# A change to a kernel

A Trainium2 kernel in raw Bass for eight cores. Each change is traced through the code before it is run; then its result is given, and at the end why.

## The inputs

The reference program's inputs, by name, type and shape, before any split over the cores:

~~~text
x: float32 [128, 32, 512]
itok_B_0_15: int32 [128]
itok_B_0_2: int32 [128]
L0_cond_weights: float32 [16, 32, 32]
L0_attn_w_qkv: float32 [6144, 512]
L0_attn_w_dense: float32 [512, 4096]
L0_cond2_W: float32 [512, 512]
L0_cond2_lora_A: float32 [5, 512, 32]
L0_cond2_lora_B_w: float32 [512, 32]
L0_ffn_qweight: int32 [512, 512]
L0_ffn_scale: float32 []
L0_ffn_zero_point: float32 []
L0_ffn_bias: float32 [512]
~~~

## The kernel

This version passes the check below. Parts that the changes do not touch are left out, as marked.

~~~python
from contextlib import ExitStack
import numpy as np
import concourse.bass as bass
from concourse import mybir
from concourse.alu_op_type import AluOpType as ALU
CORES = 8
P = 128
def build_program(nc, shapes):
    f32, f16, i32 = mybir.dt.float32, mybir.dt.float16, mybir.dt.int32
    ACT = mybir.ActivationFunctionType
    AX = mybir.AxisListType
    B, S, E, NCOND, NLAB, R, KV, G = shapes
    D = P
    TB = P // S
    TOK = B * S
    NT = TOK // P
    NC = E // P
    WT = G + 2 + NC
    VT, KT, QT, DT = 0, 1, 2, 2 + G
    PAIRS = WT // 2
    QKV_PAIRS = DT // 2
    GROUP = 6
    PROJ = G + 2
# ... lines 24 to 27 left out
    HL = ((0, 0), (0, 1), (1, 0))
# ... lines 29 to 31 left out
    x_cols = ext("x_cols", [P, NC, TOK])
    w_pairs = ext("w_pairs", [QKV_PAIRS, P, 2, E])
    w_qkv = ext("w_qkv", [KV - 1, P, DT, E])
# ... lines 35 to 42 left out
    out = nc.dram_tensor("out", [NC, P, TOK], f32, kind="ExternalOutput").ap()
# ... lines 44 to 46 left out
    with ctx:
# ... lines 48 to 51 left out
        tokens_memory = sb("tokens_memory", [P, DT, E])
        split_memory = sb("split_memory", [P, NC, E])
        WQ = [sb("WQ0", [P, DT, E]), sb("WQ1", [P, DT, E]), tokens_memory]
        WD = [sb("WD0", [P, NC, E]), sb("WD1", [P, NC, E]), split_memory]
        WS = [sb(f"WS{m}", [P, WT, 2, NC, P], f16) for m in range(2)]
        X2 = sb("X2", [P, NC, TOK])
        XN = tokens_memory[:, 0:NT, :]
        XB = XN.rearrange("p n e -> p (n e)").rearrange("p (c t) -> p c t", c=NC)
        CHL = sb("CHL", [P, 2, NC, TOK], f16)
        QHL = sb("QHL", [P, 2, B, G, S], f16)
        KHL = sb("KHL", [P, 2, B, S], f16)
        VHL = [sb(f"VHL{m}", [P, 2, NT, D], f16) for m in range(2)]
        PHL = sb("PHL", [P, 2, NT, G, S], f16)
        AHL = sb("AHL", [P, 2, G, TOK], f16)
        XHL = split_memory[:, :, :].rearrange("p c e -> p (c e)").bitcast(f16).rearrange("p (h c t) -> p h c t", h=2, c=NC)
# ... lines 67 to 76 left out
        FB = sb("FB", [P, NC, E])
        FQ = sb("FQ", [P, NC, E])
        fall = FQ[:, 0, :]
        M = sb("M", [P, NC, E])
        MHL = sb("MHL", [P, 2, NC, E], f16)
        LA = sb("LA", [P, NC, NLAB * R])
        LAHL = sb("LAHL", [P, 2, NC, NLAB * R], f16)
        LBN = PR[:, :, :].rearrange("p b s -> p (b s)").rearrange("p (c j) -> p c j", c=NC)
        LB = sb("LB", [P, E])
        BST = sb("BST", [P, E], f16)
        LOWM = sb("LOWM", [P, NT, NLAB, R])
        LOWF = sb("LOWF", [P, NT, R])
        LOWS = sb("LOWS", [P, NT, NJ, R], f16)
        LOWT = sb("LOWT", [P, TOK], f16)
        onehot = sb("onehot", [P, NT, NLAB])
        bias = sb("bias", [P, NC])
        fsc = cond[:, 2 * NT + 1:2 * NT + 3].bitcast(f32)
        mask = sb("mask", [P, S])
        ident = sb("ident", [P, P])
        ident16 = sb("ident16", [P, P], f16)
        xmaxs = sb("xmaxs", [P, 2])
        bounds = sb("bounds", [P, 8])
        gmax = [sb(f"gmax{m}", [P, GROUP]) for m in range(2)]
        gall = [sb(f"gall{m}", [P, P * GROUP]) for m in range(2)]
        wsc = [sb(f"wsc{j}", [P, 13]) for j in range(KV + 1)]
        wts = [sb(f"wts{j}", [P, 3]) for j in range(KV + 1)]
        fsum = sb("fsum", [P, 22])
        turn_in = [sb(f"turn_in{m}", [P, P]) for m in range(4)]
        turn_max = [sb(f"turn_max{m}", [P, 1]) for m in range(4)]
        turn_diag = [sb(f"turn_diag{m}", [P, 8]) for m in range(4)]
        ones = sb("ones", [P, P])
        xsc = sb("xsc", [P, 12])
        pP = [pb(f"pP{m}") for m in range(2)]
        pA = [pb(f"pA{m}") for m in range(2)]
        pD = [pb(f"pD{m}") for m in range(2)]
        pS = pb("pS")
        pT = pb("pT")
        pT16 = pT[:, :].bitcast(f16)
        pC = [*pP, pT, pS]
        pM = [*pA, *pD]
        pE = [pS, *pA, pT]
        pY = [*pP, *pA]
        pL = [pS, pD[1]]
        pTurn = [pT, pS, pS, pT]
        names = """wcond_in idx_in la_in lb_in bias_in xt_in out_done
            rows_ready pool_turn ident16_ready bd_clear bd_ready chain clear_done ones_ready
            xmax_ready cscale_ready c_done c_hi c_lo
            turn_ready turn_t turn_diag_ready turn_all turn_read
            group_max group_out group_in wscale_ready w1scale_ready d1scale_ready w0_hi w0_lo wq_hi wd_hi wq_scaled wd_scaled wq_lo wd_lo
            p_done p_hi p_lo s_done s_read s_sub exp_done p_full pr_hi pr_lo
            s_turned p_norm a_done a_hi a_lo d_done x2_done
            ffn_ready m_done m_copied f_part f_out f_in f_scaled m_hi m_lo onehot_ready
            x2_max x2_scaled x_hi x_lo xb_ready low_done low_sel low_full low_hi low_lo low_t lowt_copied
            y_done ot_ready""".split()
        s = {n: ctx.enter_context(nc.semaphore(n)) for n in names}
        gath_in = [ctx.enter_context(nc.semaphore(f"gath_in{n}")) for n in range(NT)]
        x_in = [ctx.enter_context(nc.semaphore(f"x_in{n}")) for n in range(2)]
        quant_in = [ctx.enter_context(nc.semaphore(f"quant_in{c}")) for c in range(NC)]
        base_in = [ctx.enter_context(nc.semaphore(f"base_in{c}")) for c in range(NC)]
        w_first = [ctx.enter_context(nc.semaphore(f"w_first{k}")) for k in range(QKV_PAIRS)]
        wq_in = [ctx.enter_context(nc.semaphore(f"wq_in{m}")) for m in range(3)]
        wd_in = [ctx.enter_context(nc.semaphore(f"wd_in{m}")) for m in range(3)]
        IDENT_TURN = 2
        out_parts = [(c, slice(0, TOK)) for c in range(NC - 1)] + [
            (NC - 1, slice(0, TOK // 2)), (NC - 1, slice(TOK // 2, TOK))]
        def pair32(i, k):
            if k < QKV_PAIRS:
                return WQ[i % 3][:, 2 * k:2 * k + 2, :]
            return WD[i % 3][:, 2 * k - DT:2 * k - DT + 2, :]
        def pair16(i, k, h):
            return WS[i % 2][:, 2 * k:2 * k + 2, h, :, :].rearrange("p r c d -> p r (c d)")
        def pair_scale(i, k):
            if k < QKV_PAIRS:
                return wts[i][:, min(k, 1):min(k, 1) + 1]
            return wts[i + 1][:, 2:3]
        def high_of_pair(i, k):
            if k >= QKV_PAIRS:
                return s["wd_hi"], i * (PAIRS - QKV_PAIRS) + k - QKV_PAIRS + 1
            return (s["w0_hi"], k + 1) if i == 0 else (s["wq_hi"], (i - 1) * QKV_PAIRS + k + 1)
        def scaled_pair(i, k):
            if k >= QKV_PAIRS:
                return s["wd_scaled"], i * (PAIRS - QKV_PAIRS) + k - QKV_PAIRS + 1
            return s["wq_scaled"], (i - 1) * QKV_PAIRS + k + 1
        def low_of_pair(i, k):
            if k >= QKV_PAIRS:
                return s["wd_lo"], i * (PAIRS - QKV_PAIRS) + k - QKV_PAIRS + 1
            return (s["w0_lo"], k + 1) if i == 0 else (s["wq_lo"], (i - 1) * QKV_PAIRS + k + 1)
        def group_parts(j):
            return sum((QKV_PAIRS if 1 < n < KV else 0) + (PAIRS - QKV_PAIRS if n != 2 else 0) for n in range(1, j + 1))
# ... lines 166 to 171 stand in the diff
        def chunked(ap):
            return ap.rearrange("p (c d) -> p c d", c=NC)
        block = ctx.enter_context(nc.Block())
        @block.sync
        def _(sp):
            def load_qkv(i):
                if i == 2:
                    sp.wait_ge(s["xmax_ready"], 2)
                    sp.wait_ge(s["c_done"], NT)
                if i >= 3:
                    sp.wait_ge(*low_of_pair(i - 3, QKV_PAIRS - 1))
                sp.dma_start(WQ[i % 3][:, :, :], w_qkv[i - 1]).then_inc(wq_in[i % 3], 16)
            def load_dense(i):
                if i >= 3:
                    sp.wait_ge(*low_of_pair(i - 3, PAIRS - 1))
                sp.dma_start(WD[i % 3][:, :, :], w_dense[i]).then_inc(wd_in[i % 3], 16)
            def load_fold(c):
                sp.dma_start(FQ[:, c, :].bitcast(i32), q_ffn[c]).then_inc(quant_in[c], 16)
                sp.dma_start(FB[:, c, :], w_base[c]).then_inc(base_in[c], 16)
            def load_first(k):
                sp.dma_start(pair32(0, k), w_pairs[k]).then_inc(w_first[k], 16)
            def group_rows_out(j):
                sp.wait_ge(s["group_max"], group_parts(j))
                sp.dma_start(group_rows[j], gmax[j % 2][:, :]).then_inc(s["group_out"], 16)
            def group_rows_in(j):
                sp.wait_ge(s["group_out"], 16 * j)
                if j >= 3:
                    sp.wait_ge(s["wscale_ready"], j)
                sp.dma_start(gall[j % 2][:, :], group_rows[j].rearrange("p c -> (p c)").unsqueeze(0).to_broadcast(
                    [P, P * GROUP])).then_inc(s["group_in"], 16)
            def spread_fold():
                sp.wait_ge(s["f_part"], 4)
                sp.dma_start(fold_rows_max, fsum[:, 0:4]).then_inc(s["f_out"], 16)
                sp.wait_ge(s["f_out"], 16)
                sp.dma_start(fall, fold_rows_max.rearrange("p c -> (p c)").unsqueeze(0).to_broadcast(
                    [P, P * 4])).then_inc(s["f_in"], 16)
            load_fold(0)
            load_fold(1)
            half = NT // 2
            for n in range(2):
                sp.dma_start(XN[:, n * half:(n + 1) * half, :], x_rows[n]).then_inc(x_in[n], 16)
            load_first(0)
            sp.wait_ge(s["pool_turn"], 1)
            load_fold(2)
            load_first(1)
            load_first(2)
            load_fold(3)
            load_qkv(1)
            load_dense(0)
            sp.dma_start(LBN[:, :, :], lora_b).then_inc(s["lb_in"], 16)
            load_dense(1)
            load_qkv(2)
            sp.dma_start(X2[:, :, :], x_cols).then_inc(s["xt_in"], 16)
            group_rows_out(1)
            group_rows_in(1)
            load_qkv(3)
            group_rows_out(2)
            group_rows_in(2)
            load_dense(2)
            sp.dma_start(LA[:, :, :], lora_a).then_inc(s["la_in"], 16)
            sp.dma_start(bias[:, :], ffn_bias).then_inc(s["bias_in"], 16)
            for i in range(1, KV):
                if i + 3 < KV:
                    load_qkv(i + 3)
                if i + 2 < KV:
                    load_dense(i + 2)
                if i + 2 <= KV:
                    group_rows_out(i + 2)
                    group_rows_in(i + 2)
                if i == 4:
                    spread_fold()
            for n, (c, tokens) in enumerate(out_parts):
                sp.wait_ge(s["ot_ready"], n + 1)
                sp.dma_start(out[c, :, tokens], XB[:, c, tokens]).then_inc(s["out_done"], 16)
            sp.wait_ge(s["out_done"], 16 * len(out_parts))
        @block.gpsimd
        def _(pool):
            turns = [0]
            def turn(ins):
                turns[0] += 1
# ... lines 252 to 283 left out
            for c in range(NC):
                pool.wait_ge(s["x2_done"], KV * NC - NC + c + 1)
                pool.tensor_scalar(XB[:, c, :], X2[:, c, :], bias[:, c:c + 1], None, ALU.add).then_inc(s["xb_ready"], 1)
        @block.scalar
        def _(act):
# ... lines 289 to 315 left out
            def attended(i, j):
                act.wait_ge(s["a_done"], i + 1)
                act.activation(attention(i)[:, 0, :, j * P:(j + 1) * P],
                               pE[j][:, :].rearrange("p (g t) -> p g t", g=G), ACT.Copy).then_inc(s["a_hi"], 1)
# ... lines 320 to 333 left out
            def folded_high(h):
                part = slice(h * NC // 2, (h + 1) * NC // 2)
                act.wait_ge(s["f_scaled"], 3)
                act.activation(MHL[:, 0, part, :], M[:, part, :], ACT.Copy, scale=fsum[:, 13:14]).then_inc(s["m_hi"], 1)
                if h == 0:
                    act.activation(LAHL[:, 0, :, :], LA[:, :, :], ACT.Copy, scale=fsum[:, 14:15]).then_inc(s["m_hi"], 1)
                else:
                    act.activation(BST[:, :], LB[:, :], ACT.Copy, scale=fsum[:, 15:16]).then_inc(s["m_hi"], 1)
# ... lines 342 to 344 left out
            for h in range(2):
                tiles = slice(h * NT // 2, (h + 1) * NT // 2)
                for n in range(NT)[tiles]:
                    act.wait_ge(gath_in[n], 16)
                for a in range(TB):
                    q = slice(a * S, (a + 1) * S)
# ... lines 351 to 374 left out
            for i in range(1, KV):
# ... lines 376 to 399 left out
                if i == 1:
                    for j in range(TB):
# ... lines 402 to 425 left out
            end = KV - 1
            for j in range(TB):
                attended(end, j)
            act.wait_ge(s["x2_scaled"], 1)
            for c in range(NC):
                act.wait_ge(s["x2_done"], end * NC + c + 1)
                act.activation(XHL[:, 0, c, :], X2[:, c, :], ACT.Copy, scale=xsc[:, 8:9]).then_inc(s["x_hi"], 1)
# ... lines 433 to 436 left out
            act.activation(LOWT[:, :], pT16[:, 0:TOK], ACT.Copy).then_inc(s["lowt_copied"], 1)
        @block.vector
        def _(dve):
# ... lines 440 to 445 left out
            def powers(src, power, inverse):
                yield dve.tensor_scalar(power, src, 1e-30, 2.0, ALU.max, ALU.mult)
                yield dve.tensor_scalar(power.bitcast(i32), power.bitcast(i32), 0x7F800000, None, ALU.bitwise_and)
                yield dve.tensor_scalar(inverse.bitcast(i32), power.bitcast(i32), -1.0, float(254 << 23),
                                        ALU.mult, ALU.add)
# ... lines 451 to 460 left out
            dve.tensor_scalar(rows[:, :], cond[:, 0:NT], float(S), cond[:, NT:NT + 1], ALU.mult, ALU.add).then_inc(s["rows_ready"], 1)
# ... lines 462 to 478 left out
            def group_max(i, k):
                j = i if k < QKV_PAIRS else i + 1
                column = 0 if k == 0 else k + 1
                if j >= 3 and k == (0 if j < KV else QKV_PAIRS):
                    dve.wait_ge(s["group_out"], 16 * (j - 2))
                pair_max(i, k, gmax[j % 2][:, column:column + 1]).then_inc(s["group_max"], 1)
# ... lines 485 to 500 left out
            def part_scales(j, a, b, ready):
# ... lines 502 to 505 left out
                dve.tensor_scalar(wts[j][:, a:b].bitcast(i32), sc[:, 3 + a:3 + b].bitcast(i32), -1.0, float((254 + 15) << 23),
                                  ALU.mult, ALU.add).then_inc(s[ready], 1)
# ... lines 508 to 542 left out
            def attended(i, j):
                dve.wait_ge(s["a_hi"], i * TB + j + 1)
                low(attention(i)[:, 1, :, j * P:(j + 1) * P], pE[j][:, :].rearrange("p (g t) -> p g t", g=G),
                    attention(i)[:, 0, :, j * P:(j + 1) * P], "a_lo", 1.0)
            def update(i, c):
                if i == 0 and c == 0:
                    dve.wait_ge(s["xt_in"], 16)
                dve.wait_ge(s["d_done"], i * NC + c + 1)
                dve.scalar_tensor_tensor(X2[:, c, :], pDense(i, c)[:, :], wsc[i + 1][:, 12:13], X2[:, c, :],
                                         ALU.mult, ALU.add).then_inc(s["x2_done"], 1)
            def spread(row):
                return row[:, :].unsqueeze(2).to_broadcast([P, B, S])
            def scores(i):
# ... lines 556 to 558 left out
                dve.tensor_tensor(S1[:, :, :], turned_bank,
                                  mask[:, :].unsqueeze(1).to_broadcast([P, B, S]), ALU.add).then_inc(s["s_read"], 1)
# ... lines 561 to 565 left out
            def probabilities(i):
                dve.wait_ge(s["exp_done"], i + 1)
                chained([dve.tensor_reduce(ssum[:, :], turned_bank, AX.X, ALU.add)])
# ... lines 569 to 584 left out
            chained([dve.tensor_scalar(bounds[:, 5:6].bitcast(i32), bounds[:, 4:5].bitcast(i32), -1.0,
                                       float(254 << 23), ALU.mult, ALU.add)])
            dve.tensor_scalar(bounds[:, 6:7], bounds[:, 5:6], SPLIT, None, ALU.mult).then_inc(s["cscale_ready"], 1)
            dve.tensor_scalar(wsc[0][:, 3:4], bounds[:, 2:3], 1.0, None, ALU.mult).then_inc(s["turn_read"], 1)
            chained([dve.tensor_scalar(wsc[0][:, 6:7].bitcast(i32), bounds[:, 2:3].bitcast(i32), -1.0,
                                       float(254 << 23), ALU.mult, ALU.add)])
            dve.tensor_scalar(wts[0][:, 0:1], wsc[0][:, 6:7], SPLIT, None, ALU.mult).then_inc(s["wscale_ready"], 1)
            dve.wait_ge(s["cscale_ready"], 1)
            def mixed_low(n):
                tile = slice(n * P, (n + 1) * P)
# ... lines 595 to 629 left out
                for l in range(NLAB):
                    dve.tensor_scalar(onehot[:, :, l], label[:, :], float(l), EVAC, ALU.is_equal, ALU.mult
                                      ).then_inc(s["onehot_ready"], 1)
            def folded_max(n, src):
                absmax(fsum[:, n:n + 1], src).then_inc(s["f_part"], 1)
            def folded_scales():
                largest, power, inverse = fsum[:, 4:7], fsum[:, 7:10], fsum[:, 10:13]
                both, common, undo = fsum[:, 16:17], fsum[:, 17:18], fsum[:, 18:19]
                dve.wait_ge(s["f_in"], 16)
                chained([dve.tensor_reduce(fsum[:, 19:21], fall.rearrange("q (p c) -> q c p", p=P)[:, 0:2, :],
                                           AX.X, ALU.max)])
                chained([dve.tensor_reduce(fsum[:, 5:7], fall.rearrange("q (p c) -> q c p", p=P)[:, 2:4, :],
                                           AX.X, ALU.max)])
                chained([dve.tensor_reduce(fsum[:, 4:5], fsum[:, 19:21], AX.X, ALU.max)])
                chained(powers(largest, power, inverse))
                chained([dve.tensor_scalar(both, power[:, 1:2], power[:, 2:3], 1.0 / (EVAC * SPLIT), ALU.mult, ALU.mult)])
                chained([dve.tensor_tensor(common, power[:, 0:1], both, ALU.max)])
                chained([dve.tensor_scalar(undo.bitcast(i32), common.bitcast(i32), -1.0, float(254 << 23), ALU.mult, ALU.add)])
                dve.tensor_scalar(fsum[:, 13:14], undo, SPLIT, None, ALU.mult).then_inc(s["f_scaled"], 1)
                dve.tensor_scalar(fsum[:, 14:15], inverse[:, 1:2], SPLIT, None, ALU.mult).then_inc(s["f_scaled"], 1)
                dve.tensor_scalar(fsum[:, 15:16], undo, power[:, 1:2], 1.0 / EVAC, ALU.mult, ALU.mult).then_inc(s["f_scaled"], 1)
            def folded_low(dst, src, high, scale):
                dve.scalar_tensor_tensor(dst, src, scale, high, ALU.mult, ALU.subtract).then_inc(s["m_lo"], 1)
            def folded_part(i):
                halves = [slice(0, NC // 2), slice(NC // 2, NC)]
                if i == 3:
                    dve.wait_ge(s["m_copied"], NC)
                    folded_max(0, flat(M[:, halves[0], :]))
                    dve.wait_ge(s["m_copied"], NC + 1)
                    folded_max(3, LB[:, :])
                if i == 4:
                    folded_max(1, flat(M[:, halves[1], :]))
                    dve.wait_ge(s["la_in"], 16)
                    folded_max(2, flat(LA[:, :, :]))
            def next_max(pairs):
                for pair in pairs:
                    if pair is not None:
                        group_max(*pair)
            def folded_lows(h):
                part = slice(h * NC // 2, (h + 1) * NC // 2)
                dve.wait_ge(s["m_hi"], 2 * h + 2)
                folded_low(MHL[:, 1, part, :], M[:, part, :], MHL[:, 0, part, :], fsum[:, 13:14])
                if h == 0:
                    folded_low(LAHL[:, 1, :, :], LA[:, :, :], LAHL[:, 0, :, :], fsum[:, 14:15])
                else:
                    low_rows = slice(P // 2, P)
                    folded_low(BST[low_rows, :], LB[low_rows, :], BST[low_rows, :], fsum[low_rows, 15:16])
            def first_step():
                for k in range(QKV_PAIRS):
                    if k == 2:
                        projected(0, QT)
                    pair_max(1, k, turn_in[2][:, k:k + 1]).then_inc(s["turn_ready"], 1)
                projected(0, QT + 1)
                spread_max(2, 3)
                scores_scales(0)
                group_max(0, QKV_PAIRS)
                second_scales()
                projected(0, QT + 2)
                group_max(0, QKV_PAIRS + 1)
                projected(0, QT + 3)
                group_max(2, 0)
                group_max(2, 1)
                scores(0)
                group_max(2, 2)
                projected(1, VT)
                projected(1, KT)
                probabilities(0)
                probabilities_low(0)
            def value_max():
                dve.wait_ge(s["p_done"], (KV - 1) * PROJ + VT + 1)
                absmax(turn_in[3][:, NC:NC + 1], pP[VT % 2][:, :]).then_inc(s["x2_max"], 1)
            def residual_max(c):
                dve.wait_ge(s["x2_done"], (KV - 2) * NC + c + 1)
                absmax(turn_in[3][:, c:c + 1], X2[:, c, :]).then_inc(s["x2_max"], 1)
            first_step()
            for i in range(1, KV):
                more = i + 1 < KV
                if i == KV - 1:
                    dve.wait_ge(s["p_hi"], i * PROJ + VT + 1)
                    value_max()
# ... lines 710 to 716 stand in the diff
                    ahead = [None, None, None, *ahead]
                folded_part(i)
                if i == 3:
                    one_hot()
                if i == KV - 2:
                    folded_scales()
# ... lines 723 to 734 stand in the diff
                    attended(i - 1, 1)
                if i == KV - 1:
                    attended(i - 1, 2)
                    attended(i - 1, 3)
                next_max(ahead[0:1] if i > 1 else [])
                projected(i, QT + 1)
                if i == 1:
                    for k in range(QKV_PAIRS, PAIRS):
                        pair_max(1, k, turn_in[1][:, k - QKV_PAIRS:k - QKV_PAIRS + 1]).then_inc(s["turn_ready"], 1)
                    attended(i - 1, 0)
                    attended(i - 1, 1)
                if i == KV - 1:
                    folded_lows(0)
                if more:
                    attended(i - 1, 2)
                if i > 1:
                    next_max(ahead[1:2])
                projected(i, QT + 2)
                if more:
                    attended(i - 1, 3)
                next_max(ahead[2:3] if i > 1 else [])
                if i == KV - 1:
                    folded_lows(1)
                projected(i, QT + 3)
                if i == 1:
                    next_max(ahead[0:1])
                    update(0, 0)
                    weight_scales(2, 2)
                elif i == 2:
                    weight_scales(3)
                else:
                    next_max(ahead[3:4])
                if more:
                    if i > 1:
                        update(i - 1, 0)
                    scores(i)
                    update(i - 1, 1)
                    if i == 1:
                        spread_max(1, 2, 0, 3)
                    next_max(ahead[1:2] if i == 1 else ahead[4:5] if i > 2 else ahead[3:5])
                    probabilities(i)
                    update(i - 1, 2)
                    probabilities_low(i)
# ... lines 778 to 784 stand in the diff
            probabilities(end)
            update(end - 1, 1)
            probabilities_low(end)
            residual_max(0)
            update(end - 1, 2)
            residual_max(1)
            for j in range(TB):
                attended(end, j)
            update(end - 1, NC - 1)
            for c in range(2, NC):
                residual_max(c)
# ... lines 796 to 801 stand in the diff
            dve.wait_ge(s["turn_read"], 8)
            chained([dve.tensor_scalar(xsc[:, 4:5], xsc[:, 3:4], wsc[KV][:, 12:13], EVAC * SPLIT * G * D,
                                       ALU.mult, ALU.mult)])
            chained([dve.tensor_tensor(xsc[:, 5:6], xsc[:, 4:5], xsc[:, 2:3], ALU.add)])
            chained(powers(xsc[:, 5:6], xsc[:, 6:7], xsc[:, 7:8]))
            dve.tensor_scalar(xsc[:, 8:9], xsc[:, 7:8], SPLIT, None, ALU.mult).then_inc(s["x2_scaled"], 1)
            dve.tensor_scalar(xsc[:, 9:10], xsc[:, 6:7], fsum[:, 17:18], SPLIT ** -2, ALU.mult, ALU.mult
# ... lines 809 to 815 stand in the diff
            dve.wait_ge(s["x_hi"], NC)
            dve.scalar_tensor_tensor(XHL[:, 1, NC - 1, :], X2[:, NC - 1, :], xsc[:, 8:9], XHL[:, 0, NC - 1, :],
                                     ALU.mult, ALU.subtract).then_inc(s["x_lo"], 1)
            dve.wait_ge(s["onehot_ready"], NLAB)
            for m in range(2):
                dve.wait_ge(s["low_done"], m + 1)
                tiles = slice(m * half, (m + 1) * half)
                dve.tensor_tensor(LOWM[:, tiles, :, :],
                                  pL[m][:, 0:half * NLAB * R].rearrange("p (n l r) -> p n l r", n=half, l=NLAB),
                                  onehot[:, tiles, :].unsqueeze(3).to_broadcast([P, half, NLAB, R]),
                                  ALU.mult).then_inc(s["low_sel"], 1)
            dve.wait_ge(s["low_sel"], 2)
            dve.tensor_reduce(LOWF[:, :, :], LOWM[:, :, :, :].rearrange("p n l r -> p n r l"), AX.X, ALU.add
                              ).then_inc(s["low_full"], 1)
# ... lines 830 to 839 stand in the diff
            mm = nc.tensor.matmul
            def fold(mc, between=None):
                pe.wait_ge(base_in[mc], 16)
                pe.wait_ge(s["ffn_ready"], mc + 1)
                for ic in range(NC):
                    last = mm(pM[ic][:, :], FB[:, mc, ic * P:(ic + 1) * P], FQ[:, mc, :],
                              start=(mc == 0), stop=(mc == NC - 1))
                    if mc == NC - 1:
                        last.then_inc(s["m_done"], 1)
                    if ic == 0 and between:
                        between()
            def turn(m):
                mm(pTurn[m][:, 0:P], turn_in[m][:, :], ident[:, :], start=True, stop=True).then_inc(s["turn_t"], 1)
            def spread(m, count, n=None):
                pe.wait_ge(s["turn_diag_ready"], n or m + 1)
                mm(pTurn[m][:, P:P + count], ones[:, :], turn_diag[m][:, 0:count], start=True, stop=True
                   ).then_inc(s["turn_all"], 1)
            def mix(n):
                pe.wait_ge(s["bd_ready"], TB * (n // (NT // 2) + 1))
                pe.wait_ge(x_in[n // (NT // 2)], 16)
                if n == 2:
                    pe.wait_ge(s["turn_read"], 1)
                for c in range(NC):
                    last = mm(pC[n][:, c * P:(c + 1) * P], XN[:, n, c * P:(c + 1) * P], bd[:, n, :], start=True, stop=True)
                last.then_inc(s["c_done"], 1)
            fold(0)
            fold(1)
            mix(0)
            mix(1)
            pe.wait_ge(s["pool_turn"], IDENT_TURN)
            pe.wait_ge(s["ones_ready"], 1)
            pe.wait_ge(s["turn_ready"], 3)
            turn(0)
            fold(2, lambda: spread(0, 3))
            mix(2)
            mix(3)
            def weights_split(i, k):
                pe.wait_ge(*high_of_pair(i, k))
                pe.wait_ge(*low_of_pair(i, k))
            def bank_free(i, t):
                if i * PROJ + t >= 2:
                    pe.wait_ge(s["p_lo"], i * PROJ + t - 1)
            def values(i):
                weights_split(i, VT // 2)
                bank_free(i, VT)
                for n in range(NT):
                    if i == 0:
                        pe.wait_ge(s["c_lo"], n + 1)
                    for c in range(NC):
                        for h, w in HL:
                            last = mm(pP[VT % 2][:, n * D:(n + 1) * D], CHL[:, h, c, n * P:(n + 1) * P],
                                      WS[i % 2][:, VT, w, c, :],
                                      start=(c == 0 and h + w == 0), stop=(c == NC - 1 and h == 1))
                last.then_inc(s["p_done"], 1)
            def project(i, t, between=None, chunk=NC // 2):
                weights_split(i, t // 2)
                bank_free(i, t)
                if i == 0:
                    pe.wait_ge(s["c_lo"], NT)
                for c in range(NC):
                    for w, h in HL:
                        last = mm(pP[t % 2][:, :], WS[i % 2][:, t, w, c, :], CHL[:, h, c, :],
                                  start=(c == 0 and w + h == 0), stop=(c == NC - 1 and w == 1))
                    if c == chunk and between:
                        between()
                last.then_inc(s["p_done"], 1)
            def scores(i):
                pe.wait_ge(s["p_lo"], (i + 1) * PROJ)
                if i > 0:
                    pe.wait_ge(s["a_lo"], (i - 1) * TB + 1)
                for n in range(NT):
                    for q, k in HL:
                        for j in range(TB):
                            b = n * TB + j
                            last = mm(pS[j * S:(j + 1) * S, n * P:(n + 1) * P], KHL[:, k, b, :],
                                      QHL[:, q, b, :, :].rearrange("p g t -> p (g t)"),
                                      start=(q + k == 0), stop=(q == 1))
                last.then_inc(s["s_done"], 1)
            def attend(i):
                if i == 0:
                    pe.wait_ge(s["m_copied"], NC + 1)
                if i == 1:
                    pe.wait_ge(s["turn_read"], 6)
                pe.wait_ge(s["pr_lo"], i + 1)
                for n in range(NT):
                    for v, p in HL:
                        for j in range(TB):
                            rows = slice(j * S, (j + 1) * S)
                            last = mm(pE[j][:, :].rearrange("p (g n s) -> p n g s", g=G, n=NT)[:, n, :, :],
                                      VHL[i % 2][rows, v, n, :], PHL[rows, p, n, :, :],
# ... lines 930 to 942 stand in the diff
                            for w in range(2):
# ... lines 944 to 953 stand in the diff
                for mc in range(NC):
                    last = mm(pT[:, :], LBN[:, mc, :], FQ[:, mc, :], start=(mc == 0), stop=(mc == NC - 1))
                last.then_inc(s["m_done"], 1)
            def turn_first():
                pe.wait_ge(s["turn_ready"], 5)
                turn(1)
            values(0)
            project(0, KT, turn_first)
            spread(1, 2)
            fold(3)
            def turn_second():
                pe.wait_ge(s["turn_read"], 3)
                pe.wait_ge(s["turn_ready"], 8)
                turn(2)
            project(0, QT)
            project(0, QT + 1)
            project(0, QT + 2, turn_second, 0)
            project(0, QT + 3, lambda: spread(2, 3), 0)
            fold_rows()
            pe.wait_ge(s["turn_read"], 5)
            scores(0)
            for i in range(1, KV):
                values(i)
                project(i, KT)
                if i > 1:
                    attend(i - 1)
                project(i, QT)
                project(i, QT + 1)
                if i == 1:
                    attend(i - 1)
                project(i, QT + 2)
                project(i, QT + 3)
                if i < KV - 1:
                    dense(i - 1, 0)
                    scores(i)
                    for c in range(1, NC):
                        if i == 1 and c == 2:
                            pe.wait_ge(s["a_lo"], TB)
                            pe.wait_ge(s["turn_ready"], 10)
                            mm(pTurn[0][:, 0:P], turn_in[1][:, :], ident[:, :], start=True, stop=True).then_inc(s["turn_t"], 1)
                        dense(i - 1, c)
                    if i == 1:
                        pe.wait_ge(s["turn_diag_ready"], 4)
                        mm(pTurn[0][:, P:P + 2], ones[:, :], turn_diag[1][:, 0:2], start=True, stop=True
                           ).then_inc(s["turn_all"], 1)
            end = KV - 1
            dense(end - 1, 0, [0])
            scores(end)
            dense(end - 1, 0, [1])
            dense(end - 1, 1)
            dense(end - 1, 2)
            dense(end - 1, 3, [0])
# ... lines 1006 to 1027 stand in the diff
                for ic in range(NC):
                    for h, w in HL:
                        last = mm(pL[n // 2][:, at:at + NLAB * R], XHL[:, h, ic, n * P:(n + 1) * P], LAHL[:, w, ic, :],
                                  start=(ic == 0 and h + w == 0), stop=(ic == NC - 1 and h == 1))
# ... lines 1032 to 1052 stand in the diff
    from concourse.bass_utils import run_bass_kernel_spmd
    x, w_qkv, w_dense = np.asarray(x), np.asarray(L0_attn_w_qkv), np.asarray(L0_attn_w_dense)
    B, S, E = x.shape
    lora_a = np.asarray(L0_cond2_lora_A)
    NLAB, _, R = lora_a.shape
    KV, G = 8, 4
    NC, BC = E // P, B // CORES
    NT, TB = BC * S // P, P // S
    def chunk_rows(a):
        return np.ascontiguousarray(a.reshape(NC, P, -1).transpose(1, 0, 2))
    def chunks(a):
        return np.ascontiguousarray(a.reshape(NC, P, -1))
    by_head = w_qkv.reshape(KV * (G + 2), P, E)
    q, k, v = by_head[:KV * G].reshape(KV, G, P, E), by_head[KV * G:KV * G + KV], by_head[KV * G + KV:]
    tiles = np.concatenate([v[:, None], k[:, None], q], axis=1)
    tiles = tiles.reshape(KV, G + 2, P, NC, P).transpose(0, 4, 1, 3, 2).reshape(KV, P, G + 2, E)
    dense = w_dense.reshape(NC, P, KV, G, P).transpose(2, 4, 0, 3, 1).reshape(KV, P, NC, E)
    def per_token(idx):
        return np.ascontiguousarray(np.repeat(idx.reshape(NT, TB), S, axis=1).T)
    def turned(a):
        return np.ascontiguousarray(a.reshape(NT, TB, -1).transpose(1, 0, 2).reshape(a.shape))
    shared = {
        "w_pairs": np.ascontiguousarray(tiles[0].reshape(P, (G + 2) // 2, 2, E).transpose(1, 0, 2, 3)),
        "w_qkv": np.ascontiguousarray(tiles[1:]),
        "w_dense": np.ascontiguousarray(dense),
        "w_cond": np.ascontiguousarray(np.asarray(L0_cond_weights)),
        "w_base": chunks(np.asarray(L0_cond2_W)),
        "q_ffn": chunks(np.asarray(L0_ffn_qweight).T),
        "lora_a": chunk_rows(lora_a.transpose(1, 0, 2).reshape(E, NLAB * R)),
        "lora_b": chunk_rows(np.tile(np.asarray(L0_cond2_lora_B_w), (1, P // R))),
        "ffn_bias": np.ascontiguousarray(np.asarray(L0_ffn_bias).reshape(NC, P).T),
    }
    affine = np.tile(np.array([[L0_ffn_scale, L0_ffn_zero_point]], dtype=np.float32).view(np.int32), (P, 1))
    position = np.tile(np.arange(S, dtype=np.int32), TB).reshape(P, 1)
    cond, label = np.asarray(itok_B_0_15), np.asarray(itok_B_0_2)
    in_maps = []
    for core in range(CORES):
        part = slice(core * BC, (core + 1) * BC)
        xc = x[part].reshape(BC * S, E)
        in_maps.append({**shared,
                        "x_rows": np.ascontiguousarray(xc.reshape(2, NT // 2, P, E).transpose(0, 2, 1, 3)),
                        "x_cols": chunk_rows(turned(x[part]).reshape(BC * S, E).T),
                        "cond_rows": np.concatenate([per_token(cond[part]), position,
                                                     per_token(turned(label[part])), affine], axis=1)})
    nc = bacc.Bacc("TRN2", target_bir_lowering=False, num_devices=1)
    build_program(nc, (BC, S, E, L0_cond_weights.shape[0], NLAB, R, KV, G))
    res = run_bass_kernel_spmd(nc, in_maps, core_ids=list(range(CORES)))
    parts = [turned(res.results[core]["out"].transpose(2, 0, 1).reshape(BC, S, E)) for core in range(CORES)]
    return np.concatenate(parts, axis=0)
~~~

## The check

Each version is built for the chip and then run in the instruction-level simulator with its race detector on. The run must end, and the outputs must be finite and agree with the reference within bounds. A version can fail by a data race, a semaphore race, a deadlock, NaN or inf, wrong values, a read of memory that it has not written, or a refusal by the build. The simulator fills memory that was never written with NaN and refuses most reads of bytes that still belong to an earlier tile.

## Change 1, to the kernel above

~~~diff
--- before.py
+++ after.py
@@ -166,6 +166,9 @@
         def attention(i):
             return AHL if i < KV - 1 else QHL[:, :, :, :, :].rearrange("p h b g s -> p h (b g s)").rearrange(
                 "p h (g t) -> p h g t", g=G)
+        def result_bank(n):
+            c, tokens = out_parts[n]
+            return (pD[0] if n == NC else pY[c])[:, 0:tokens.stop - tokens.start]
         def pDense(i, c):
             return pP[3 - c] if i == KV - 2 and c >= 2 else pD[c % 2]
         turned_bank = pS[:, :].rearrange("p (b t) -> p b t", b=B)
@@ -710,7 +713,7 @@
                 if i > 1:
                     projected(i, VT)
                 if i == 2:
-                    group_max(2, QKV_PAIRS)
+                    group_max(3, QKV_PAIRS - 1)
                 ahead = [(i + 2, k) for k in range(QKV_PAIRS)] if i + 2 < KV else []
                 ahead += [(i + 1, k) for k in range(QKV_PAIRS, PAIRS)] if more and i > 1 else []
                 if i + 2 == KV:
@@ -723,12 +726,14 @@
                 if i > 1:
                     projected(i, KT)
                 if i == 2:
-                    group_max(2, QKV_PAIRS + 1)
+                    group_max(2, QKV_PAIRS)
                 if i > 2:
                     weight_scales(i + 1)
                 if i > 1:
                     attended(i - 1, 0)
                 projected(i, QT)
+                if i == 2:
+                    group_max(2, QKV_PAIRS + 1)
                 if i == 1:
                     weight_scales(1)
                 if i > 1:
@@ -778,7 +783,6 @@
                     update(i - 1, 3)
                     if i == 1:
                         second_dense_scale()
-                        next_max(ahead[2:3])
             end = KV - 1
             scores(end)
             update(end - 1, 0)
@@ -796,6 +800,7 @@
             end = KV - 1
             update(end, 0)
             spread_max(3, NC + 1, n=4)
+            update(end, 1)
             dve.wait_ge(s["turn_all"], 5)
             dve.tensor_reduce(xsc[:, 2:3], pTurn[3][:, P:P + NC], AX.X, ALU.max).then_inc(s["turn_read"], 1)
             dve.tensor_scalar(xsc[:, 3:4], pTurn[3][:, P + NC:P + NC + 1], 1.0, None, ALU.mult).then_inc(s["turn_read"], 1)
@@ -809,7 +814,8 @@
                               ).then_inc(s["x2_scaled"], 1)
             dve.wait_ge(s["x2_scaled"], 2)
             for c in range(1, NC):
-                update(end, c)
+                if c > 1:
+                    update(end, c)
                 dve.wait_ge(s["x_hi"], c)
                 dve.scalar_tensor_tensor(XHL[:, 1, c - 1, :], X2[:, c - 1, :], xsc[:, 8:9], XHL[:, 0, c - 1, :],
                                          ALU.mult, ALU.subtract).then_inc(s["x_lo"], 1)
@@ -830,10 +836,10 @@
             dve.wait_ge(s["low_hi"], 1)
             dve.tensor_tensor(LOWS[:, :, 1::2, :], LOWF[:, :, :].unsqueeze(2).to_broadcast([P, NT, 2, R]),
                               LOWS[:, :, 0::2, :], ALU.subtract).then_inc(s["low_lo"], 1)
-            for c, tokens in out_parts:
+            for n, (c, tokens) in enumerate(out_parts):
                 dve.wait_ge(s["xb_ready"], c + 1)
-                dve.wait_ge(s["y_done"], c + 1)
-                dve.scalar_tensor_tensor(XB[:, c, tokens], pY[c][:, tokens], xsc[:, 9:10], XB[:, c, tokens], ALU.mult, ALU.add
+                dve.wait_ge(s["y_done"], n + 1)
+                dve.scalar_tensor_tensor(XB[:, c, tokens], result_bank(n), xsc[:, 9:10], XB[:, c, tokens], ALU.mult, ALU.add
                                          ).then_inc(s["ot_ready"], 1)
         @block.tensor
         def _(pe):
@@ -930,13 +936,13 @@
                                       start=(v + p == 0), stop=(v == 1))
                 last.then_inc(s["a_done"], 1)
             def dense(i, c, pieces=range(2)):
+                spans = [slice(j * P, (j + 1) * P) for j in range(TB)] if (i, c) == (KV - 1, 0) else [slice(0, TOK)]
                 if 0 in pieces:
                     weights_split(i, (DT + c) // 2)
                     if i == KV - 1 and c < 2:
                         pe.wait_ge(s["x2_done"], i * NC + c - 3)
                     elif not (i == KV - 2 and c >= 2) and i * NC + c >= 2:
                         pe.wait_ge(s["x2_done"], i * NC + c - 1)
-                    spans = [slice(j * P, (j + 1) * P) for j in range(TB)] if (i, c) == (KV - 1, 0) else [slice(0, TOK)]
                     for j, tokens in enumerate(spans):
                         pe.wait_ge(s["a_hi"], (i + 1) * TB - len(spans) + j + 1)
                         for g in range(G):
@@ -944,10 +950,11 @@
                                 mm(pDense(i, c)[:, tokens], WS[i % 2][:, DT + c, w, g, :], attention(i)[:, 0, g, tokens],
                                    start=(j == 0 and g == 0 and w == 0), stop=False)
                 if 1 in pieces:
-                    pe.wait_ge(s["a_lo"], (i + 1) * TB)
-                    for g in range(G):
-                        last = mm(pDense(i, c)[:, :], WS[i % 2][:, DT + c, 0, g, :], attention(i)[:, 1, g, :],
-                                  start=False, stop=(g == G - 1))
+                    for j, tokens in enumerate(spans):
+                        pe.wait_ge(s["a_lo"], (i + 1) * TB - len(spans) + j + 1)
+                        for g in range(G):
+                            last = mm(pDense(i, c)[:, tokens], WS[i % 2][:, DT + c, 0, g, :], attention(i)[:, 1, g, tokens],
+                                      start=False, stop=(j == len(spans) - 1 and g == G - 1))
                     last.then_inc(s["d_done"], 1)
             def fold_rows():
                 pe.wait_ge(s["lb_in"], 16)
@@ -1006,22 +1013,29 @@
             attend(end)
             dense(end - 1, 3, [1])
             for c in range(NC):
-                dense(end, c)
-                if c == 0:
+                dense(end, c, [0])
+                if c == 1:
                     pe.wait_ge(s["x2_max"], NC + 1)
                     turn(3)
-                if c == 1:
+                if c == 2:
                     spread(3, NC + 1, 5)
-            def feed_forward(ic, oc):
-                for w, h in HL:
-                    last = mm(pY[oc][:, :], MHL[:, w, ic, oc * P:(oc + 1) * P], XHL[:, h, ic, :],
-                              start=(ic == 0 and w + h == 0), stop=(ic == NC - 1 and w == 1))
-                if ic == NC - 1:
-                    last.then_inc(s["y_done"], 1)
+                dense(end, c, [1])
+            def feed_forward(ic, oc, products=HL):
+                for n, (c, tokens) in enumerate(out_parts):
+                    if c != oc:
+                        continue
+                    if ic == 0 and n == NC:
+                        pe.wait_ge(s["x2_done"], KV * NC - 1)
+                    for w, h in products:
+                        last = mm(result_bank(n), MHL[:, w, ic, oc * P:(oc + 1) * P], XHL[:, h, ic, tokens],
+                                  start=(ic == 0 and w + h == 0), stop=(ic == NC - 1 and w == 1))
+                    if ic == NC - 1 and HL[-1] in products:
+                        last.then_inc(s["y_done"], 1)
             pe.wait_ge(s["m_lo"], 4)
-            pe.wait_ge(s["x_lo"], 1)
-            for oc in range(NC):
-                feed_forward(0, oc)
+            for ic in range(2):
+                pe.wait_ge(s["x_lo"], ic + 1)
+                for oc in range(NC):
+                    feed_forward(ic, oc)
             pe.wait_ge(s["x_lo"], NC)
             for n in range(NT):
                 at = n % 2 * NLAB * R
@@ -1032,21 +1046,23 @@
                 if n % 2:
                     last.then_inc(s["low_done"], 1)
             for oc in range(NC):
-                feed_forward(1, oc)
+                feed_forward(2, oc)
             pe.wait_ge(s["low_lo"], 1)
             pe.wait_ge(s["ident16_ready"], 1)
             for n in range(NT):
                 last = nc.tensor.transpose(pT16[:, n * P:(n + 1) * P], LOWS[:, n, :, :].rearrange("p j r -> p (j r)"),
                                            ident16[:, :])
             last.then_inc(s["low_t"], 1)
+            def low_rank(oc):
+                for n, (c, tokens) in enumerate(out_parts):
+                    if c == oc:
+                        mm(result_bank(n), BST[:, oc * P:(oc + 1) * P], LOWT[:, tokens], start=False, stop=False)
             for oc in range(NC // 2):
-                feed_forward(2, oc)
+                feed_forward(NC - 1, oc, HL[:-1])
             pe.wait_ge(s["lowt_copied"], 1)
             for oc in range(NC):
-                if oc >= NC // 2:
-                    feed_forward(2, oc)
-                mm(pY[oc][:, :], BST[:, oc * P:(oc + 1) * P], LOWT[:, :], start=False, stop=False)
-                feed_forward(NC - 1, oc)
+                low_rank(oc)
+                feed_forward(NC - 1, oc, HL[-1:] if oc < NC // 2 else HL)
 def kernel(x, itok_B_0_15, itok_B_0_2, L0_cond_weights, L0_attn_w_qkv, L0_attn_w_dense, L0_cond2_W,
            L0_cond2_lora_A, L0_cond2_lora_B_w, L0_ffn_qweight, L0_ffn_scale, L0_ffn_zero_point, L0_ffn_bias):
     import concourse.bacc as bacc
~~~

### Trace

1. Hunks in diff order.
 - `result_bank(n)` is new: pD[0] for n == NC, otherwise pY[c], cut to the part's width.
 - `group_max(3, QKV_PAIRS - 1)` goes after `projected(2, VT)`. `group_max(2, QKV_PAIRS)` moves after KT and `group_max(2, QKV_PAIRS + 1)` after QT. `next_max(ahead[2:3])` at i == 1 goes away.
 - `update(end, 1)` moves up, ahead of the `turn_all` wait. The loop skips it.
 - The final evacuation waits `y_done` n+1 and reads `result_bank(n)`.
 - `dense` runs piece 1 over `spans` with a stepped `a_lo` wait.
 - The last dense loop splits pieces around `turn(3)` and `spread(3, ...)`.
 - `feed_forward` goes over `out_parts`, with a `products` argument and an `x2_done` wait.
 - Chunk order changes: ic 0 and 1 first, then low rank, ic 2, part of ic 3.
 - `low_rank` is new and writes per part.

2. Sizes. KV=8, G=4. The four-entry `pE` and `pY` and the bank shapes imply TB=4, S=32, NC=4, NT=4, TOK=512. PAIRS=5, QKV_PAIRS=3, PROJ=6. `out_parts` is (0,0:512), (1,0:512), (2,0:512), (3,0:256), (3,256:512).

3. Does the moved group maximum break the `group_max` counts? `group_parts` gives 2, 5, 10 for j = 1, 2, 3. DVE issues (0,3),(0,4) for 2, then (2,0),(2,1),(2,2) for 5. At i=1, `ahead` is (3,0),(3,1),(3,2), and slices 0:1 and 1:2 still run, giving 7. At i=2 come (3,2), (2,3), (2,4): 10. Then `next_max(ahead[0:1])` issues (4,0), after the new (2,4) line. The old order of increments was the same sequence, so the tenth increment still completes group 3.

4. Are the buffers of that group safe? (3,2) writes `gmax[1]` column 3. Group 1 left that buffer when (3,0) waited `group_out` 16, earlier on DVE. (4,0) writes `gmax[0]` after `group_out` 32. The tile read is WQ[0], loaded by `load_qkv(3)`; its overwriter `load_qkv(6)` waits the low of pair (3,2), which needs scales formed from group 3. WD[2] is likewise held until the low of pair (2,4). The wait inside `pair_max` stands in a left-out part.

5. Could the delay close a cycle? SP at loop i=1 waits `group_max` 10 after `load_qkv(4)` and `load_dense(3)`. DVE reaches (2,4) after `projected(2, QT)`, which needs weights 2, scaled by `weight_scales(2, 2)` at i=1, and `attended(1, 0)`, which needs `attend(1)` on PE after KT of i=2. Neither needs group 3. `weight_scales(3)`, the consumer, comes after QT+3. No cycle shows in printed lines.

6. `update(end, 1)` early: does it read ready data? It waits `d_done` 30. `wsc[8]` column 12 is already read by `update(end, 0)`. X2 chunk 1 was written by `update(6, 1)` and `residual_max(1)` waited `x2_done` 26 on DVE. The page on the Vector engine warns that DVE order alone does not protect a read after write (the Trainium skill, "VectorE: DVE Perf Modes"); that semaphore wait is the protection. The later read of the new chunk by the low part waits `x_hi` 2, which ACT raises after `x2_done` 30. Closed.

7. Does the tail deadlock? PE by hand:
 - c=0: `dense(7,0)` waits `x2_done` 25, then `a_hi` 29..32, then `a_lo` 29..32; `d_done` 29.
 - c=1: piece 0 waits `x2_done` 26; `x2_max` 5; `turn(3)`; piece 1; `d_done` 30.
 - c=2: piece 0 waits `x2_done` 28+2-1 = 29; spread waits `turn_diag_ready` 5; piece 1; `d_done` 31.
 - c=3: waits `x2_done` 30; `d_done` 32.
 DVE: attended(7,0..3), update(6,3), residual_max(2) and (3) bring `x2_max` to 5. `update(7,0)` needs 29. `spread_max` needs `turn(3)`, at c=1. `update(7,1)` needs 30, from c=1, and gives the 30 that c=3 waits for. Only then comes `turn_all` 5, given at c=2 after, among others, its waits for 29 and the diagonal. Every wait points backwards.

8. Does `turn(3)` overwrite live PSUM? pTurn[3] is pT, which is also pE[3]. Its readers are ACT and DVE in `attended(7, 3)`. `dense(7,0,[1])` ends with `a_lo` 32 before `turn(3)` is issued. Between piece 0 and piece 1 of chunk 1 the open bank is pD[1], of chunk 2 pD[0]; pT is a separate bank, so its start flag clears no open group.

9. Split low pieces of `dense(7,0)`: only j=0, g=0, w=0 starts, clearing the bank; the other three spans overwrite on clear bits, and piece 1 adds on set bits per span. Each 128-column span gets its four low products once. `stop` is true on the last span only; the PSUM page says the flag has no observable effect on hardware (the Trainium skill, "PSUM — Partial Sum Buffer"). How a simulator would treat unstopped columns is not printed. For all other (i,c), one span gives `(i+1)*4 - 1 + 0 + 1`, as before, and `spans` is now bound even for `pieces=[1]`.

10. Is pD[0] free for part 4? Its last user is `dense(7,2)`, read by `update(7,2)`, which raises `x2_done` to 7*4+3 = 31. `feed_forward(0, 3)` waits `KV * NC - 1` = 31 before the starting matmul. DVE reaches `update(7,2)` after x_lo 1, with `d_done` 31 already coming from PE's earlier work, so nothing hangs. pL uses pS and pD[1], disjoint from pD[0]; pD[1] is read by `update(7,3)`, covered through `x_lo` 4, `x_hi` 4, `x2_done` 32.

11. Are the other result banks free? pP[1] and pP[0] held dense(6,2) and (6,3), read before `x2_done` 28; pA banks were pE[1] and pE[2], covered by `a_lo` 32.

12. Sum per part. ic=0: three products, first starts. ic=1 after `x_lo` 2, ic=2 after `x_lo` 4. For oc 0 and 1: ic=3 with (0,0),(0,1), no increment since HL[-1] is absent; then low rank, then (1,0) with stop and `y_done`. For oc 2 and 3: low rank, then all three. Every part gets 12 products and one low-rank product. Nothing is lost or doubled. `low_rank` follows `lowt_copied`, and the `x_lo` waits cover XHL highs because DVE waited `x_hi` first.

13. Evacuation. `y_done` rises once per part in order 0,1,2,3,4, so n+1 matches. At n=3 DVE reads pA[1] while PE may still write pD[0]; the PSUM page makes collisions a matter of the same bank, and these differ. Destination XB and source are both [P,256]; `xb_ready` c+1 covers the Pool write. `ot_ready` still reaches 5 for SP.

14. Pool may now add the bias to chunk 1 sooner, after `x2_done` 30. That writes tokens_memory, whose last weight load is qkv 5, finished long before; chunk 0 was already allowed to be written at 29.

15. Weighing. No fault follows from the printed lines. The riskiest new access is the starting matmul into pD[0] for the last half chunk, closed by `pe.wait_ge(s["x2_done"], KV * NC - 1)`. What stays open is the left-out helper code and the narrowed stop flag; neither shows a failure. The forecast is that the version should pass.

Verdict before the run: it passes the check (chance of passing: 87 in 100).

### Result

The version passed the check. It also gave the right result on a Trainium2 chip.

## Why change 1 passed

A near version failed with a data race:

~~~text
PsumBankConflict: PSUM bank conflict (core 0): DVE READ(pA1) and the earlier PE WRITE(pA1) both use PSUM bank 3, partitions 0-31, and nothing orders them: the earlier instruction is PE instruction #2205 and engine DVE is only synchronized with PE instructions through #2202.
Prior Instruction I-4016 :  PE Matmult out=[dt.float32@pA1_set+256:[[512, 128], [1, 256]]] in=[dt.float16@split_memory_set+1792:[[4096, 128], [1, 256]], dt.float16@MHL_set+3968:[[4096, 128], [1, 128]]] start_tensor_calc=False stop_tensor_calc=True tile_size=(128, 128) tile_position=(0, 0)  update:S[y_done]++1
[cut]
~~~

From that version to this one:

~~~diff
--- before.py
+++ after.py
@@ -167,4 +167,7 @@
             return AHL if i < KV - 1 else QHL[:, :, :, :, :].rearrange("p h b g s -> p h (b g s)").rearrange(
                 "p h (g t) -> p h g t", g=G)
+        def result_bank(n):
+            c, tokens = out_parts[n]
+            return (pD[0] if n == NC else pY[c])[:, 0:tokens.stop - tokens.start]
         def pDense(i, c):
             return pP[3 - c] if i == KV - 2 and c >= 2 else pD[c % 2]
@@ -837,5 +840,5 @@
                 dve.wait_ge(s["xb_ready"], c + 1)
                 dve.wait_ge(s["y_done"], n + 1)
-                dve.scalar_tensor_tensor(XB[:, c, tokens], pY[c][:, tokens], xsc[:, 9:10], XB[:, c, tokens], ALU.mult, ALU.add
+                dve.scalar_tensor_tensor(XB[:, c, tokens], result_bank(n), xsc[:, 9:10], XB[:, c, tokens], ALU.mult, ALU.add
                                          ).then_inc(s["ot_ready"], 1)
         @block.tensor
@@ -1018,11 +1021,13 @@
                     spread(3, NC + 1, 5)
                 dense(end, c, [1])
-            y_parts = [[slice(0, TOK)]] * (NC - 1) + [[slice(0, TOK // 2), slice(TOK // 2, TOK)]]
             def feed_forward(ic, oc, products=HL):
-                for tokens in y_parts[oc] if ic == NC - 1 else [slice(0, TOK)]:
+                for n, (c, tokens) in enumerate(out_parts):
+                    if c != oc:
+                        continue
+                    if ic == 0 and n == NC:
+                        pe.wait_ge(s["x2_done"], KV * NC - 1)
                     for w, h in products:
-                        last = mm(pY[oc][:, tokens], MHL[:, w, ic, oc * P:(oc + 1) * P], XHL[:, h, ic, tokens],
-                                  start=(ic == 0 and w + h == 0),
-                                  stop=(ic == NC - 1 and w == 1 and tokens == y_parts[oc][-1]))
+                        last = mm(result_bank(n), MHL[:, w, ic, oc * P:(oc + 1) * P], XHL[:, h, ic, tokens],
+                                  start=(ic == 0 and w + h == 0), stop=(ic == NC - 1 and w == 1))
                     if ic == NC - 1 and HL[-1] in products:
                         last.then_inc(s["y_done"], 1)
@@ -1050,5 +1055,7 @@
             last.then_inc(s["low_t"], 1)
             def low_rank(oc):
-                mm(pY[oc][:, :], BST[:, oc * P:(oc + 1) * P], LOWT[:, :], start=False, stop=False)
+                for n, (c, tokens) in enumerate(out_parts):
+                    if c == oc:
+                        mm(result_bank(n), BST[:, oc * P:(oc + 1) * P], LOWT[:, tokens], start=False, stop=False)
             for oc in range(NC // 2):
                 feed_forward(NC - 1, oc, HL[:-1])
~~~

The easiest place to break is the last output chunk, which is evacuated in two halves. When DVE reads the first half, PE may still be multiplying the second half. The PSUM page forbids two engines in one bank and quadrant at once, even at different columns.

The near version kept both halves in `pY[oc][:, tokens]`. Its message shows DVE reading pA1 while PE instruction I-4016 writes `pA1_set+256`, 256 columns wide, in bank 3; DVE is synchronized only through #2202, and the write is #2205. DVE's wait for part n covers that part's matmuls and not the next part's three.

Here `result_bank(n)` gives `pD[0] if n == NC else pY[c]`, and the products, `low_rank` and the DVE read all use it. The second half therefore fills another bank while pA[1] is read. It also starts its own bank, so its `start` matmul clears no bits of the first half.

The new bank needs its own guard. `update(7, 2)` reads pD[0] and raises `x2_done` to 31. `pe.wait_ge(s["x2_done"], KV * NC - 1)` waits for 31 before the starting matmul.

The trace in hindsight. The forecast was right. Steps 10 and 13 decided it: bank pD[0] is free at 31, and DVE's read of pA[1] no longer shares a bank with PE's remaining writes.

Step 15 named the pD[0] start as riskiest. The near message points rather at the shared bank, which step 13 had closed.

Recounted: `group_max` 2, 5, 10; `d_done` 29 to 32; `x2_done` 25, 26, 29, 30, 31; twelve products and one low-rank product per part. 

Step 4 left `pair_max`'s wait open, and step 9 the single `stop`; the pass settles both for the simulator, and the reported chip run gave right values. Steps 4, 5, 7 and 14 lean partly on left-out lines (scales, `spread_max`, early Pool code).

To carry over. When a PSUM result is drained in parts while the tensor engine still computes later parts, check that each part has its own bank, or at least its own quadrants, not merely its own columns, and that the borrowed bank's last reader is waited for before the starting matmul.
